# A change to a kernel

A Trainium2 kernel in raw Bass. Each change is traced through the code before it is run; then its result is given, and at the end why.

## The inputs

From the reference program:

~~~python
kernel_name = 'mk_adj_ffn_d1_adj_r2_81d2a6'
_drawn_inputs = setup_inputs
def setup_inputs(seed: int=0):
    np.random.seed(seed)
    _w = jnp.asarray
    def _rec_inputs():
        import jax
        import jax.numpy as jnp
        _gk = jax.random.key(seed)
        x = -0.0002928 + 1 * jax.random.normal(jax.random.fold_in(_gk, 1), (2048, 512), jnp.float32)
        _a = jax.random.bernoulli(jax.random.fold_in(_gk, 2), 0.000976562, (2048, 2048))
        _af = _a.astype(jnp.float32)
        adj = _af
        return (x, adj)
    x, adj = _rec_inputs()
    def _L0_gnn_setup():
        import jax, jax.numpy as jnp
        import numpy as np
        import math
        SENT_DIM = 512
        N_SENT = 2048
        key = jax.random.key(seed)
        ks = jax.random.split(key, 8)
        D = SENT_DIM
        s = 1.0 / math.sqrt(D)
        return {'sent_embed': jax.random.normal(ks[0], (N_SENT, D), dtype=jnp.float32), 'adj_tensor': jax.random.randint(ks[1], (N_SENT, N_SENT), 0, 2).astype(jnp.float32), 'W_q': jax.random.uniform(ks[2], (D, D), jnp.float32, -s, s), 'b_q': jax.random.uniform(ks[3], (D,), jnp.float32, -s, s), 'W_k': jax.random.uniform(ks[4], (D, D), jnp.float32, -s, s), 'b_k': jax.random.uniform(ks[5], (D,), jnp.float32, -s, s), 'W_v': jax.random.uniform(ks[6], (D, D), jnp.float32, -s, s), 'b_v': jax.random.uniform(ks[7], (D,), jnp.float32, -s, s)}
    _L0_gnn_all = _L0_gnn_setup()
    _L0_gnn_in = {k: v for k, v in _L0_gnn_all.items() if k in ('W_q', 'b_q', 'W_k', 'b_k', 'W_v', 'b_v')}
    del _L0_gnn_all
    def _L0_ffn_setup():
        import jax, jax.numpy as jnp
        import numpy as np
        B, S, D, E, K, F = (2, 1024, 512, 8, 2, 1024)
        def _swiglu(x, wg, wu, wd):
            return jax.nn.silu(x @ wg) * (x @ wu) @ wd
        key = jax.random.key(seed)
        ks = jax.random.split(key, 9)
        std = 0.02
        return {'X': jax.random.normal(ks[0], (B, S, D), jnp.float32), 'Wr': jax.random.normal(ks[1], (D, E), jnp.float32) * std, 'Wg_s': jax.random.normal(ks[2], (D, F), jnp.float32) * std, 'Wu_s': jax.random.normal(ks[3], (D, F), jnp.float32) * std, 'Wd_s': jax.random.normal(ks[4], (F, D), jnp.float32) * std, 'Wg': jax.random.normal(ks[5], (E, D, F), jnp.float32) * std, 'Wu': jax.random.normal(ks[6], (E, D, F), jnp.float32) * std, 'Wd': jax.random.normal(ks[7], (E, F, D), jnp.float32) * std}
    _L0_ffn_all = _L0_ffn_setup()
    _L0_ffn_in = {k: v for k, v in _L0_ffn_all.items() if k in ('Wr', 'Wg_s', 'Wu_s', 'Wd_s', 'Wg', 'Wu', 'Wd')}
    del _L0_ffn_all
    return {'x': x, 'adj': adj, 'L0_gnn_W_q': _L0_gnn_in['W_q'], 'L0_gnn_b_q': _L0_gnn_in['b_q'], 'L0_gnn_W_k': _L0_gnn_in['W_k'], 'L0_gnn_b_k': _L0_gnn_in['b_k'], 'L0_gnn_W_v': _L0_gnn_in['W_v'], 'L0_gnn_b_v': _L0_gnn_in['b_v'], 'L0_ffn_Wr': _L0_ffn_in['Wr'], 'L0_ffn_Wg_s': _L0_ffn_in['Wg_s'], 'L0_ffn_Wu_s': _L0_ffn_in['Wu_s'], 'L0_ffn_Wd_s': _L0_ffn_in['Wd_s'], 'L0_ffn_Wg': _L0_ffn_in['Wg'], 'L0_ffn_Wu': _L0_ffn_in['Wu'], 'L0_ffn_Wd': _L0_ffn_in['Wd']}
def setup_inputs(seed=0):
    import zlib
    import numpy as np
    out = dict(_drawn_inputs(seed))
    spreads = {}
    factors = {'L0_gnn_b_q': 30.586, 'L0_gnn_b_k': 64.0, 'L0_gnn_b_v': 3.156}
    for name, (base, spread) in spreads.items():
        noise = np.random.default_rng([zlib.crc32(name.encode()), seed]).standard_normal(out[name].shape)
        drawn = base * np.exp(spread * noise) if base else spread * noise
        out[name] = jnp.asarray(drawn.astype(out[name].dtype))
    for name, factor in factors.items():
        out[name] = (out[name] * factor).astype(out[name].dtype)
    return out
~~~

## The kernel

This version passes the check below. Parts that the changes do not touch are left out, as marked.

~~~python
from contextlib import ExitStack
import concourse.bass as bass
from concourse import mybir
F32 = mybir.dt.float32
F32R = mybir.dt.float32r
I32 = mybir.dt.int32
U32 = mybir.dt.uint32
ALU = mybir.AluOpType
ACT = mybir.ActivationFunctionType
AX = mybir.AxisListType.X
P = 128
LN_EPS = 1e-5
MASKED = -10000.0
def gnn_moe(nc, x, adj, w_q, b_q, w_k, b_k, w_v, b_v, w_r, wg_s, wu_s, wd_s, wg, wu, wd, out):
    T, D = x.shape
    E, _, F = wg.shape
    NT = T // P
    DC = D // P
# ... lines 19 to 23 left out
    MAX_TILES = NT + 2 * T // P + E
    SLOT_TILES = MAX_TILES + 2
    ROW = D + 2
    assert D == 512 and F == 1024 and E == 8 and NT == 16
    acc = nc.dram_tensor("acc", [T + P, D], F32, kind="Internal").ap()
    tokens = nc.dram_tensor("tokens", [T, ROW], F32, kind="Internal").ap()
    slots = nc.dram_tensor("slots", [(SLOT_TILES - NT) * P, ROW], F32, kind="Internal").ap()
    with ExitStack() as ctx:
        BASE = 16512
        def at(name, offset, shape, dtype=F32):
            return nc.alloc_sbuf_tensor_at(name, shape, dtype, offset=BASE + offset)
        K = 1024
        ctx.enter_context(nc.sbuf_tensor("arena", [P, 207 * K], mybir.dt.uint8))
        xnT = {"h": at("xnT_h", 0, [P, DC, T], F32R), "l": at("xnT_l", 32 * K, [P, DC, T], F32R)}
        v = {"h": at("v_h", 64 * K, [P, NT, D], F32R), "l": at("v_l", 96 * K, [P, NT, D], F32R)}
        A = {"h": at("A_h", 128 * K, [P, DC, D], F32R), "l": at("A_l", 136 * K, [P, DC, D], F32R)}
# ... lines 40 to 45 left out
        x_t = at("x_t", 188 * K, [P, 2, D])
        x1 = at("x1", 192 * K, [P, D])
        x2T = at("x2T", 194 * K, [P, DC, P])
        x2row = at("x2row", 196 * K, [P, ROW])
# ... lines 50 to 55 left out
        wvT = {"h": at("wvT_h", 144 * K, [P, DC, D], F32R), "l": at("wvT_l", 152 * K, [P, DC, D], F32R)}
        xn = at("xn", 184 * K, [P, 2, D])
        xT1 = {"h": at("xT1_h", 168 * K, [P, 2, DC, P], F32R), "l": at("xT1_l", 172 * K, [P, 2, DC, P], F32R)}
        v_f = at("v_f", 176 * K, [P, 2, D])
        bk_rep = at("bk_rep", 192 * K, [P, DC, P])
        bv_row = at("bv_row", 196 * K, [P, D])
# ... lines 62 to 67 stand in the diff
        e_x = at("e_x", 176 * K, [P, ROW])
        e_xT = {"h": at("e_xT_h", 179 * K, [P, DC, P], F32R), "l": at("e_xT_l", 181 * K, [P, DC, P], F32R)}
        hid = at("hid", 183 * K, [P, 2, 512])
        sil = at("sil", 187 * K, [P, 2, 512])
        hT = {"h": at("hT_h", 191 * K, [P, FC, P], F32R), "l": at("hT_l", 195 * K, [P, FC, P], F32R)}
# ... lines 73 to 75 left out
        def keep(name, shape, dtype=F32):
            n = 4
            for k in shape[1:]:
                n *= k
            t = at(name, small[0], shape, dtype)
            small[0] += -(-n // 32) * 32
            assert small[0] <= 207 * K
            return t
        ident = keep("ident", [P, P])
        before = keep("before", [P, P])
# ... lines 86 to 89 left out
        c2 = keep("c2", [P, DC, 2], F32R)
        c2_raw = keep("c2_raw", [P, DC])
        bb = keep("bb", [P, 1])
# ... lines 93 to 102 stand in the diff
        rden = keep("rden", [P, 1])
        lg = keep("lg", [P, E])
        tok = keep("tok", [P, NT], I32)
# ... lines 106 to 134 left out
        meta_next = keep("meta_next", [P, 2])
        meta = keep("meta", [P, 2])
        bank = [ctx.enter_context(nc.psum_tensor(f"bank{n}", [P, 512], F32)) for n in range(8)]
        sems = {}
        def sem(name):
            if name not in sems:
                sems[name] = ctx.enter_context(nc.semaphore(name))
            return sems[name]
        def wait(eng, name, value):
            if isinstance(value, int) and value <= 0:
                return
            eng.wait_ge(sem(name), value)
        def wait_apart(eng, name, value):
            wait(eng, name, value)
            if not isinstance(value, int):
                eng.sem_inc(sem(f"waits_{eng.engine.name}"), 1)
        def rows(a, t):
            return a[bass.ds(t * P, P), :]
        PASSES = (("h", "h"), ("h", "l"), ("l", "h"))
        def product(pe, o, lhs, rhs, chunks, first=True, last=True):
            n = 0
            for c in chunks:
                for a, b in PASSES:
                    n += 1
                    mm = pe.matmul(o, lhs(a, c), rhs(b, c), start=first and n == 1,
# ... lines 160 to 162 left out
        SPLIT_GU = 2 * DC
        SPLIT_DN = 4
        UNPLACED = 2
        EARLY = 12
        def queries_follow(j, b, nxt):
# ... lines 168 to 173 stand in the diff
            sp.dma_start(wq_raw[:], w_q.rearrange("(p c) n -> p c n", c=DC)).then_inc(sem("in_wq"), 16)
# ... lines 175 to 184 stand in the diff
                    load_x(2 * j + b, b)
            wait(sp, "ln1_done", NT)
            wait(sp, "wv_turned", DC)
            sp.dma_start(adj_t[:], rows(adj, 0)).then_inc(sem("adj_in"), 16)
            def attention_step(i, b, after):
                if not isinstance(i, int) or i < NT - 1:
                    wait(sp, "scored", 4 * i + 4)
                    sp.dma_start(adj_t[:], rows(adj, i + 1)).then_inc(sem("adj_in"), 16)
                if not isinstance(i, int) or i < NT:
                    wait(sp, "x1_done", i - 1)
                    sp.dma_start(x_t[:, b, :], rows(x, i)).then_inc(sem(f"xr_in{b}"), 16)
                if after:
                    wait(sp, "x1_done", i)
                    sp.dma_start(rows(acc, i - 1), x1[:]).then_inc(sem("x1_out"), 16)
                    wait(sp, "x2_done", i)
                    wait(sp, "x2meta", i)
                    sp.dma_start(rows(tokens, i - 1), x2row[:]).then_inc(sem("x2_out"), 16)
            attention_step(0, 0, False)
            attention_step(1, 1, True)
            with sp.Fori(1, NT // 2 - 1) as j:
# ... lines 205 to 221 stand in the diff
                load_send(k // 2, k)
            with sp.Fori(1, NT // 2) as j:
# ... lines 224 to 229 left out
            def load_gate_up(e, s):
                for m, w in enumerate((wg, wu)):
                    sp.dma_start(gu_raw[s][m][:], w[bass.ds(e, 1), :, :].rearrange("e (c p) f -> p (e c) f", p=P)).then_inc(sem(f"gu_in{s}"), 16)
            def load_down(e):
                wait(sp, "dn_l", SPLIT_DN * (e + 1))
                sp.dma_start(dn_raw[:], wd[bass.ds(e, 1), :, :].rearrange("e (c p) d -> p (e c) d", p=P)).then_inc(sem("dn_in"), 16)
            load_gate_up(0, 1)
            load_down(0)
            wait(sp, "up_done", NT)
# ... lines 239 to 248 left out
            wait(sp, "e_x_in", n_tiles * 16 + 32)
# ... lines 250 to 255 left out
        def _(pool):
            pool.memset(ident[:], 0.0).then_inc(sem("pz"), 1)
            pool.memset(before[:], 1.0).then_inc(sem("pz"), 1)
            pool.memset(ones[:], 1.0).then_inc(sem("consts"), 1)
            pool.memset(neg_half[:], -0.5).then_inc(sem("consts"), 1)
            pool.memset(base[:], 0.0).then_inc(sem("consts"), 1)
            pool.iota(iota8[:], pattern=[[1, E]], base=0, channel_multiplier=0,
                      allow_small_or_imprecise_dtypes=True).then_inc(sem("consts"), 1)
            pool.iota(tok[:], pattern=[[P, NT]], base=0, channel_multiplier=1).then_inc(sem("tok"), 1)
            pool.wait_ge(sem("pz"), 2)
            pool.affine_select(out=ident[:], in_=ident[:], compare_op=ALU.not_equal, fill=1.0, base=0,
                               pattern=[[-1, P]], channel_multiplier=1).then_inc(sem("consts"), 1)
            pool.affine_select(out=before[:], in_=before[:], compare_op=ALU.is_gt, fill=0.0, base=0,
# ... lines 269 to 281 stand in the diff
            pool.wait_ge(sem("pad"), 2)
            pool.dma_start(acc[T:T + P, :], padrow[:, 0:D]).then_inc(sem("pad_out"), 16)
            with pool.Fori(0, SLOT_TILES - NT) as t:
# ... lines 285 to 297 stand in the diff
                                        y[:], None, compute_op=ALU.add).then_inc(sem("added"), 16)
                pool.wait_ge(sem("added"), g * 16 + 16)
            pool.wait_ge(sem("pad_out"), 16 * (SLOT_TILES - NT + 1))
            with pool.Fori(0, UNPLACED) as g:
                add(g)
            pool.wait_ge(sem("table"), 1)
            with pool.Fori(0, NT // 2) as j:
                add(j + UNPLACED)
                for k in range(4):
# ... lines 307 to 309 left out
                    pool.tensor_copy(send[:, k, D:D + 1], routes[:, bass.ds(t, 1), 2 * E + 2 + k % 2]).then_inc(sem("addressed"), 1)
                    pool.tensor_copy(idx[:, k:k + 1], pos_i[:, k % 2, bass.ds(t, 1)]).then_inc(sem("addressed"), 1)
# ... lines 312 to 318 left out
        def _(pe):
            pe.wait_ge(sem("consts"), 6)
            pe.wait_ge(sem("in_wv"), 16)
            for c in range(DC):
                for o in range(DC):
                    mm = pe.transpose(bank[c][:, o * P:(o + 1) * P], wv_raw[:, o, c * P:(c + 1) * P], ident[:])
# ... lines 325 to 329 left out
            for c in range(2 * DC + 1):
                for o in range(DC):
                    lhs = (wk_raw[:, o, c * P:(c + 1) * P] if c < DC else
                           wq_raw[:, o, (c - DC) * P:(c - DC + 1) * P] if c < 2 * DC else bk_rep[:, o, :])
                    mm = pe.matmul(bank[5][:, 2 * c:2 * c + 2], lhs, bqk[:, :, o], start=o == 0, stop=o == DC - 1)
# ... lines 335 to 342 left out
            def before_attention(t, b, this, prev):
                if this:
                    wait(pe, "ln1_done", t + 1)
                    wait(pe, "xT1_l", t - 1)
                    for c in range(DC):
                        mm = pe.transpose(bank[b][:, c * P:(c + 1) * P], xn[:, b, c * P:(c + 1) * P], ident[:])
                    mm.then_inc(sem("xn_turned"), 1)
                if prev:
                    wait(pe, "xT1_l", t)
                    wait(pe, "v_f_done", t - 2)
                    product(pe, bank[3 - b][:], lambda a, c: xT1[a][:, 1 - b, c, :],
                            lambda b_, c: wvT[b_][:, c, :], range(DC)).then_inc(sem("v_ps"), 1)
                    wait(pe, "sq_done", t - 2)
                    for n in range(2 * DC):
                        mm = pe.matmul(bank[5 - b][:, 0:2], xT1["hl"[n // DC]][:, 1 - b, n % DC, :],
                                       c2[:, n % DC, :], start=n == 0, stop=n == 2 * DC - 1)
                    mm.then_inc(sem("sq_ps"), 1)
# ... lines 360 to 367 left out
            def queries(j, half):
                for c in range(2):
                    m = 2 * half + c
                    mm = product(pe, bank[7][:, c * 256:(c + 1) * 256], lambda a, d: A[a][:, d, m * P:(m + 1) * P],
                                 lambda b, d: xnT[b][:, d, bass.ds(j * 256, 256)], range(DC))
                mm.then_inc(sem("y_ps"), 1)
            def scores(i, b, n):
                wait(pe, "scored", 4 * (i - 1) + n + 1)
                product(pe, bank[n][:], lambda a, c: yT[a][:, c, b * P:(b + 1) * P],
                        lambda b_, c: xnT[b_][:, c, n * 512:(n + 1) * 512], range(DC)).then_inc(sem("scores"), 1)
            def turn(i, b, g):
                wait(pe, "exp_done", i + 1)
                wait(pe, "pT_l", 4 * i + g - 1)
                for c in range(4):
                    k = 4 * g + c
                    mm = pe.transpose(bank[4 + g % 2][:, c * P:(c + 1) * P], sc[:, b, k * P:(k + 1) * P], ident[:])
                mm.then_inc(sem("p_turned"), 1)
# ... lines 385 to 391 left out
            def attention_step(j, b, this=True, nxt=True, prev=True):
                i = 2 * j + b
                if nxt:
                    if b == 1:
                        wait(pe, "yT_l", 2 * j + 4)
                    scores(i + 1, 1 - b, 0)
                    scores(i + 1, 1 - b, 1)
                if this:
                    turn(i, b, 0)
                    turn(i, b, 1)
# ... lines 402 to 407 stand in the diff
                if nxt:
                    scores(i + 1, 1 - b, 2)
                if prev:
                    wait(pe, "x2T_done", i)
                    for c in range(DC):
                        mm = pe.matmul(bank[7][:, 0:E], x2T[:, c, :], w_r_sb[:, c, :], start=c == 0, stop=c == DC - 1)
                    mm.then_inc(sem("logits"), 1)
# ... lines 415 to 432 left out
                if prev:
                    wait(pe, "logits_read", i)
                    wait(pe, "picked", i)
                    if ahead:
# ... lines 437 to 442 stand in the diff
            pe.wait_ge(sem("sq_done"), NT)
            queries(0, 0)
# ... lines 445 to 447 left out
            for n in range(KB):
                scores(0, 0, n)
            attention_step(0, 0, prev=False)
            attention_step(0, 1)
            with pe.Fori(1, NT // 2 - 1) as j:
                attention_step(j, 0)
# ... lines 454 to 466 stand in the diff
                    n = 2 * f + m
                    return product(pe, bank[n][:], lambda a, c: e_xT[a][:, c, :],
                                   lambda b, c: (gu_h if b == "h" else gu_l)[s][m][:, c, f * 512:(f + 1) * 512], range(DC))
                def turn_hidden(f):
                    wait(pe, f"hid{f}", g + 1)
                    wait(pe, f"hT_l{f}", g)
                    for c in range(4):
                        mm = pe.transpose(bank[4 + f][:, c * P:(c + 1) * P], hid[:, f, c * P:(c + 1) * P], ident[:])
                    mm.then_inc(sem(f"h_turned{f}"), 1)
                def down(chunks):
                    return product(pe, bank[6][:], lambda a, c: hT[a][:, c, :],
                                   lambda b, c: (dn_h if b == "h" else dn_l)[:, c, :], chunks,
                                   first=chunks[0] == 0, last=chunks[-1] == FC - 1)
                wait(pe, "e_xT_l", g + 1)
                project(0, 0, "silu0").then_inc(sem("gate0"), 1)
                project(1, 0, "hid0").then_inc(sem("up0"), 1)
                project(0, 1, "silu1").then_inc(sem("gate1"), 1)
                turn_hidden(0)
                project(1, 1, "hid1").then_inc(sem("up_done"), 1)
                wait(pe, "hT_l0", g + 1)
                wait(pe, "y_done", g)
                wait(pe, "dn_l", downs)
                down(range(0, 2))
                turn_hidden(1)
                down(range(2, 4))
# ... lines 492 to 498 stand in the diff
                expert_tile(g, 0, SPLIT_DN)
            pe.wait_ge(sem("table"), 1)
            with pe.Fori(0, E // 2) as j:
                for k in range(2):
# ... lines 503 to 505 left out
                    wait_apart(pe, "gu_l", e * SPLIT_GU + 2 * SPLIT_GU)
# ... lines 507 to 509 left out
        def _(act):
            def copy(o, i, scale=None):
                return act.activation(o, i, ACT.Copy) if scale is None else act.activation(o, i, ACT.Copy, scale=scale)
            act.wait_ge(sem("in_wk"), 16)
            copy(wk["h"][:], wk_raw[:]).then_inc(sem("wqk_h"), 1)
            act.wait_ge(sem("in_wq"), 16)
            copy(wq["h"][:], wq_raw[:]).then_inc(sem("wqk_h"), 1)
            for c in range(DC):
                wait(act, "wv_turned", c + 1)
                copy(wvT["h"][:, c, :], bank[c][:]).then_inc(sem("wvT_h"), 1)
            for c in range(DC):
                wait(act, "A_ps", c + 1)
                copy(A["h"][:, c, :], bank[c][:]).then_inc(sem("A_h"), 1)
            act.wait_ge(sem("biases"), 1)
            act.wait_ge(sem("wqk_l"), 2)
            def before_attention(t, b, this, prev):
                if this:
                    wait(act, "xn_turned", t + 1)
                    wait(act, "sq_ps", t - 1)
                    wait(act, "xnT_h", t - 1)
                    wait(act, "xT1_l", t - 1)
                    copy(xT1["h"][:, b, :, :], bank[b][:].rearrange("p (c q) -> p c q", c=DC)).then_inc(sem("xT1_h"), 1)
                    wait(act, "xT1_h", t + 1)
                    copy(xnT["h"][:, :, bass.ds(t * P, P)], xT1["h"][:, b, :, :].bitcast(F32)).then_inc(sem("xnT_h"), 1)
                if prev:
                    wait(act, "v_f_done", t)
                    copy(v["h"][:, bass.ds(t - 1, 1), :], v_f[:, 1 - b:2 - b, :]).then_inc(sem("v_h"), 1)
            before_attention(0, 0, True, False)
            before_attention(1, 1, True, True)
            before_attention(2, 0, True, True)
            before_attention(3, 1, True, True)
            with act.Fori(2, NT // 2) as j:
# ... lines 542 to 547 stand in the diff
            def probabilities(i, b):
                wait(act, "nmx_done", i + 1)
                act.activation(sc[:, b, :], sc[:, b, :], ACT.Exp, bias=nmx[:, b:b + 1],
                               accum_out=den[:, b:b + 1]).then_inc(sem("exp_done"), 1)
            def group(i, g):
                n = 4 * i + g
                wait(act, "p_turned", n + 1)
                wait(act, "attended", n - 1)
                wait(act, "pT_l", n - 1)
                copy(pT["h"][:, g % 2, :], bank[4 + g % 2][:]).then_inc(sem("pT_h"), 1)
            def attention_step(j, b, this=True, nxt=True, prev=True):
                i = 2 * j + b
                if prev:
# ... lines 561 to 563 left out
                    wait(act, "x2_done", i - 1)
                    act.activation(x1[:], bank[6][:], ACT.Relu, scale=rden[:, 0:1]).then_inc(sem("relu_done"), 1)
# ... lines 566 to 591 left out
            attention_step(0, 0, prev=False)
            attention_step(0, 1)
            with act.Fori(1, NT // 2 - 1) as j:
                attention_step(j, 0)
# ... lines 596 to 625 stand in the diff
                    wait(act, f"hid{f}", g)
                    act.activation(sil[:, f, :], bank[2 * f][:], ACT.Silu).then_inc(sem(f"silu{f}"), 1)
                    if f == 0:
                        pieces(g, split, 0, 3)
                for f in range(2):
                    wait(act, f"h_turned{f}", g + 1)
                    wait(act, "down_done", g)
                    wait(act, f"hT_l{f}", g)
                    copy(hT["h"][:, 4 * f:4 * f + 4, :], bank[4 + f][:].rearrange("p (c q) -> p c q", c=4)
                         ).then_inc(sem(f"hT_h{f}"), 1)
                    if f == 0:
                        pieces(g, split, 3, 6)
                turned_rows(g + 1)
                wait(act, "meta_next", g + 2)
                act.dma_start(e_x[:], rows(source, row)).then_inc(sem("e_x_in"), 16)
                wait(act, "down_done", g + 1)
                wait(act, "meta", g + 1)
# ... lines 643 to 653 stand in the diff
            expert_tile(EARLY, tokens, EARLY + 2, (None, 1, 1))
            with act.Fori(EARLY + 1, NT - 2) as g:
                expert_tile(g, tokens, g + 2)
# ... lines 657 to 661 left out
            with act.Fori(0, E // 2) as j:
                for k in range(2):
                    e = 2 * j + k
                    first = act.value_load(table[0:1, bass.ds(e + 1, 1)], min_val=NT, max_val=MAX_TILES)
                    end = act.value_load(table[0:1, bass.ds(e + 2, 1)], min_val=NT, max_val=MAX_TILES)
# ... lines 667 to 677 stand in the diff
                dve.tensor_scalar(bk_rep[:, c, :], ones[:], bqk[:, 1, c:c + 1], None, ALU.mult).then_inc(sem("bk_rep"), 1)
            for n, (w, raw) in enumerate(((wk, wk_raw), (wq, wq_raw))):
                dve.wait_ge(sem("wqk_h"), n + 1)
                minus(w["l"][:], raw[:], w["h"][:]).then_inc(sem("wqk_l"), 1)
            for c in range(DC):
                dve.wait_ge(sem("wvT_h"), c + 1)
                minus(wvT["l"][:, c, :], bank[c][:], wvT["h"][:, c, :]).then_inc(sem("wvT_l"), 1)
# ... lines 685 to 690 left out
            dve.tensor_copy(c2[:, :, 0], c2_raw[:]).then_inc(sem("c2_done"), 1)
            dve.wait_ge(sem("c2_done"), 1)
            minus(c2[:, :, 1], c2_raw[:], c2[:, :, 0]).then_inc(sem("c2_done"), 1)
# ... lines 694 to 714 stand in the diff
                    minus(xT1["l"][:, b, :, :], bank[b][:].rearrange("p (c q) -> p c q", c=DC),
                          xT1["h"][:, b, :, :]).then_inc(sem("xT1_l"), 1)
                if prev:
                    wait(dve, "v_ps", t)
                    wait(dve, "v_h", t - 2)
                    wait(dve, "v_l", t - 2)
                    dve.tensor_tensor(v_f[:, 1 - b, :], bank[3 - b][:], bv_row[:], ALU.add).then_inc(sem("v_f_done"), 1)
                    wait(dve, "sq_ps", t)
                    wait(dve, "sq_done", t - 1)
                    dve.tensor_reduce(tsum[:], bank[5 - b][:, 0:2], AX, ALU.add).then_inc(sem("sq_sum"), 1)
                    wait(dve, "sq_sum", t)
                    dve.tensor_scalar(s_q[:, bass.ds(t - 1, 1)], tsum[:], bb[:, 0:1], SCALE, ALU.add,
                                      ALU.mult).then_inc(sem("sq_done"), 1)
# ... lines 728 to 741 stand in the diff
                wait(dve, "yT_l", n)
                for c in range(2):
                    m = 2 * half + c
                    ins = dve.tensor_scalar(y_f[:, c, :], bank[7][:, c * 256:(c + 1) * 256], c1[:, m:m + 1], SCALE,
                                            ALU.add, ALU.mult)
                ins.then_inc(sem("yT_f"), 1)
                wait(dve, "yT_h", n + 1)
                minus(yT["l"][:, 2 * half:2 * half + 2, :], y_f[:], yT["h"][:, 2 * half:2 * half + 2, :]).then_inc(sem("yT_l"), 1)
            def mask(i, b, n):
                wait(dve, "scores", 4 * i + n + 1)
                if n == 0:
                    wait(dve, "adj_in", i * 16 + 16)
                    wait(dve, "p_turned", 4 * (i - 1))
# ... lines 755 to 757 left out
            def fill_zeros(i, b, n):
# ... lines 759 to 761 left out
                dve.tensor_scalar(fill[:], part, 0.0, MASKED, ALU.is_equal, ALU.mult).then_inc(sem("zeros"), 1)
# ... lines 763 to 771 left out
            def group(i, g):
                n = 4 * i + g
                wait(dve, "pT_h", n + 1)
                minus(pT["l"][:, g % 2, :], bank[4 + g % 2][:], pT["h"][:, g % 2, :]).then_inc(sem("pT_l"), 1)
            ROUTER = 15
            def attention_step(j, b, this=True, nxt=True, prev=True):
                i = 2 * j + b
                if prev:
                    wait(dve, "exp_done", i)
                    wait(dve, "relu_done", i - 1)
                    dve.reciprocal(rden[:], den[:, 1 - b:2 - b]).then_inc(sem("rden_done"), 1)
                    wait(dve, "relu_done", i)
# ... lines 784 to 794 stand in the diff
                if this:
                    group(i, 0)
# ... lines 797 to 843 left out
                if prev:
# ... lines 845 to 852 left out
                    dve.tensor_copy(rsel[:], rank[:]).then_inc(sem("ranked"), 1)
# ... lines 854 to 860 left out
            attention_step(0, 0, prev=False)
            attention_step(0, 1)
            with dve.Fori(1, NT // 2 - 1) as j:
                attention_step(j, 0)
# ... lines 865 to 895 stand in the diff
                    wait(dve, "up0" if f == 0 else "up_done", g + 1)
                    wait(dve, f"h_turned{f}", g)
                    dve.tensor_tensor(hid[:, f, :], bank[2 * f + 1][:], sil[:, f, :], ALU.mult).then_inc(sem(f"hid{f}"), 1)
                    if f == 0:
                        wait(dve, "added", g * 16)
                        wait(dve, "y_done", g)
                        wait(dve, "meta_next", g + 1)
                        dve.tensor_copy(meta[:].bitcast(I32), meta_next[:].bitcast(I32)).then_inc(sem("meta"), 1)
                        pieces(g, split, 0, 2)
                        hidden(g, 0)
                        pieces(g, split, 2, 3)
                pieces(g, split, 3, 4)
                hidden(g, 1)
                turned_rows(g + 1)
                pieces(g, split, 4, SPLIT_GU)
# ... lines 911 to 919 left out
            def place_picks():
# ... lines 921 to 934 left out
                then(dve.tensor_scalar(off[:], bnd[:, 1:E + 1], float(P), -float(P * NT), ALU.mult, ALU.add))
                for k in range(2):
                    for e in range(E):
                        then(dve.tensor_scalar(place[:, :, e], routes[:, :, k * E + e], off[:, e:e + 1], None, ALU.mult))
                    then(dve.tensor_reduce(where[:], place[:], AX, ALU.add))
# ... lines 940 to 948 stand in the diff
            with dve.Fori(UNPLACED, EARLY) as g:
                expert_tile(g)
            expert_tile(EARLY, (None, 1, 1))
            with dve.Fori(EARLY + 1, NT) as g:
                expert_tile(g)
            with dve.Fori(0, E // 2) as j:
                for k in range(2):
# ... lines 956 to 958 left out
                    when = dve.value_load(table[0:1, bass.ds(e + 16, 1)], min_val=0, max_val=MAX_TILES)
# ... lines 960 to 983 left out
~~~

## The check

Each version is built for the chip and then run in the instruction-level simulator with its race detector on. The run must end, and the outputs must be finite and agree with the reference within bounds. A version can fail by a data race, a semaphore race, a deadlock, NaN or inf, wrong values, a read of memory that it has not written, or a refusal by the build. The simulator fills memory that was never written with NaN and refuses most reads of bytes that still belong to an earlier tile.

## Change 1, to the kernel above

~~~diff
--- before.py
+++ after.py
@@ -62,6 +62,7 @@
         gu_h = [[at(f"gu{s}{m}_h", 64 * K * s + 32 * K * m, [P, DC, F], F32R) for m in range(2)] for s in range(2)]
         gu_l = [[at(f"gu{s}{m}_l", 64 * K * s + 32 * K * m + 16 * K, [P, DC, F], F32R) for m in range(2)] for s in range(2)]
         gu_raw = [[at(f"gu{s}{m}_raw", 64 * K * s + 32 * K * m + 16 * K, [P, DC, F]) for m in range(2)] for s in range(2)]
+        gate_s_raw = at("gate_s_raw", 128 * K, [P, DC, F])
         dn_h = at("dn_h", 128 * K, [P, FC, D], F32R)
         dn_l = at("dn_l", 144 * K, [P, FC, D], F32R)
         dn_raw = at("dn_raw", 160 * K, [P, FC, D])
@@ -93,10 +94,10 @@
         s_q = keep("s_q", [P, NT])
         iota8 = keep("iota8", [P, E])
         stat = keep("stat", [P, 6])
-        mv = keep("mv", [P, 2])
-        var_e = keep("var_e", [P, 1])
+        mv = keep("mv", [P, 2, 2])
+        var_e = keep("var_e", [P, 2])
         neg_half = keep("neg_half", [P, 1])
-        rstd = keep("rstd", [P, 1])
+        rstd = keep("rstd", [P, 2])
         mx4 = keep("mx4", [P, KB])
         nmx = keep("nmx", [P, 2])
         den = keep("den", [P, 2])
@@ -168,6 +169,10 @@
             return nxt and b == 0 and (not isinstance(j, int) or j + 1 < NT // 2)
         @block.sync
         def _(sp):
+            def load_x(t, b):
+                sp.dma_start(x_t[:, b, :], rows(x, t)).then_inc(sem(f"x_in{b}"), 16)
+            load_x(0, 0)
+            load_x(1, 1)
             sp.dma_start(bqk[:, 0, :], b_q.rearrange("(p c) -> p c", c=DC)).then_inc(sem("in_b"), 16)
             sp.dma_start(bqk[:, 1, :], b_k.rearrange("(p c) -> p c", c=DC)).then_inc(sem("in_b"), 16)
             sp.dma_start(wk_raw[:], w_k.rearrange("(p c) n -> p c n", c=DC)).then_inc(sem("in_wk"), 16)
@@ -175,10 +180,6 @@
             sp.dma_start(wv_raw[:], w_v.rearrange("(c p) n -> p c n", p=P)).then_inc(sem("in_wv"), 16)
             sp.dma_start(bv_row[:], b_v.rearrange("(a n) -> a n", a=1).broadcast_to([P, D])).then_inc(sem("in_bv"), 16)
             sp.dma_start(w_r_sb[:], w_r.rearrange("(c p) e -> p c e", p=P)).then_inc(sem("in_wr"), 16)
-            def load_x(t, b):
-                sp.dma_start(x_t[:, b, :], rows(x, t)).then_inc(sem(f"x_in{b}"), 16)
-            load_x(0, 0)
-            load_x(1, 1)
             with sp.Fori(1, NT // 2) as j:
                 for b in range(2):
                     wait(sp, "ln1_done", 2 * j + b - 1)
@@ -205,17 +206,19 @@
                 attention_step(2 * j, 0, True)
                 attention_step(2 * j + 1, 1, True)
             attention_step(NT - 2, 0, True)
+            wait(sp, "y_ps", NT)
+            sp.dma_start(gate_s_raw[:], wg_s.rearrange("(c p) f -> p c f", p=P)).then_inc(sem("gate_s_in"), 16)
             attention_step(NT - 1, 1, True)
             wait(sp, "scores", 4 * NT)
-            for m, w in enumerate((wg_s, wu_s)):
-                sp.dma_start(gu_raw[0][m][:], w.rearrange("(c p) f -> p c f", p=P)).then_inc(sem("gu_in0"), 16)
+            sp.dma_start(gu_raw[0][1][:], wu_s.rearrange("(c p) f -> p c f", p=P)).then_inc(sem("gu_in0"), 16)
+            wait(sp, "p_turned", 4 * NT)
+            sp.dma_start(e_x[:], rows(tokens, 0)).then_inc(sem("e_x_in"), 16)
             attention_step(NT, 0, True)
             wait(sp, "ranked", NT)
             wait(sp, "x1_out", 16 * NT)
             wait(sp, "x2_out", 16 * NT)
             sp.wait_ge(sem("pad_out"), 16 * (SLOT_TILES - NT + 1))
             sp.dma_start(dn_raw[:], wd_s.rearrange("(c p) d -> p c d", p=P)).then_inc(sem("dn_in"), 16)
-            sp.dma_start(e_x[:], rows(tokens, 0)).then_inc(sem("e_x_in"), 16)
             def load_send(t, k):
                 sp.dma_start(send[:, k, :], rows(tokens, t)).then_inc(sem(f"send_in{k}"), 16)
             for k in range(4):
@@ -269,13 +272,20 @@
                                pattern=[[1, P]], channel_multiplier=-1).then_inc(sem("consts"), 1)
             pool.memset(padrow[:, 0:D + 1], 0.0).then_inc(sem("pad"), 1)
             pool.iota(padrow[:, D + 1:ROW].bitcast(I32), pattern=[[0, 1]], base=T, channel_multiplier=1).then_inc(sem("pad"), 1)
-            def power(n):
+            def power(n, b):
                 wait(pool, "var", n)
-                pool.tensor_tensor(rstd[:], var_e[:], neg_half[:], ALU.pow).then_inc(sem("rstd"), 1)
-            with pool.Fori(0, NT // 2) as j:
+                pool.tensor_tensor(rstd[:, b:b + 1], var_e[:, b:b + 1], neg_half[:], ALU.pow).then_inc(sem("rstd"), 1)
+            power(1, 0)
+            power(2, 1)
+            with pool.Fori(0, NT // 2 - 1) as j:
                 for b in range(2):
                     t = 2 * j + b
-                    power(t + 1)
+                    pool.wait_ge(sem("xT1_l"), t + 1)
+                    pool.tensor_copy(xnT["l"][:, :, bass.ds(t * P, P)],
+                                     xT1["l"][:, b, :, :].bitcast(F32)).then_inc(sem("xnT_l"), 1)
+                    power(t + 3, b)
+            for t in range(NT - 2, NT):
+                for b in [t % 2]:
                     pool.wait_ge(sem("xT1_l"), t + 1)
                     pool.tensor_copy(xnT["l"][:, :, bass.ds(t * P, P)],
                                      xT1["l"][:, b, :, :].bitcast(F32)).then_inc(sem("xnT_l"), 1)
@@ -285,13 +295,15 @@
                 pool.dma_start(rows(slots, t), padrow[:]).then_inc(sem("pad_out"), 16)
             pool.wait_ge(sem("tok"), 1)
             pool.memset(x2row[:, D:D + 1], 1.0).then_inc(sem("x2_weight"), 1)
-            def label(t):
+            def label(t, b):
                 wait(pool, "x2_out", t * 16)
                 pool.tensor_copy(x2row[:, D + 1:ROW].bitcast(I32), tok[:, bass.ds(t, 1)]).then_inc(sem("x2meta"), 1)
-                power(NT + t + 1)
-            label(0)
-            with pool.Fori(1, NT) as t:
-                label(t)
+                power(NT + t + 1, b)
+            label(0, 0)
+            label(1, 1)
+            with pool.Fori(1, NT // 2) as j:
+                label(2 * j, 0)
+                label(2 * j + 1, 1)
             def add(g):
                 wait_apart(pool, "y_done", g + 1)
                 pool.indirect_dma_start(acc, bass.IndirectOffsetOnAxis(ap=meta[:, 1:2].bitcast(I32), axis=0),
@@ -402,6 +414,8 @@
                 if prev:
                     wait(pe, "x2_done", i)
                     wait(pe, "ranked", i - 1)
+                    if not this:
+                        wait(pe, "e_xT_l", 1)
                     for c in range(DC):
                         mm = pe.transpose(bank[7][:, c * P:(c + 1) * P], x2row[:, c * P:(c + 1) * P], ident[:])
                     mm.then_inc(sem("x2_turned"), 1)
@@ -437,6 +451,12 @@
                         wait(pe, "yT_f", 2 * j + 4)
                     pe.matmul(bank[7][:, 0:E], before[:], both[:], start=True, stop=True)
                     pe.matmul(bank[7][:, E:2 * E], ones[:], both[:], start=True, stop=True).then_inc(sem("counted"), 1)
+            def turn_rows(g):
+                wait(pe, "e_x_in", g * 16 + 16)
+                wait(pe, "e_xT_l", g)
+                for c in range(DC):
+                    mm = pe.transpose(bank[7][:, c * P:(c + 1) * P], e_x[:, c * P:(c + 1) * P], ident[:])
+                mm.then_inc(sem("x_turned"), 1)
             pe.wait_ge(sem("xnT_h"), NT)
             pe.wait_ge(sem("xnT_l"), NT)
             pe.wait_ge(sem("v_l"), NT)
@@ -454,13 +474,9 @@
                 attention_step(j, 1)
             attention_step(NT // 2 - 1, 0)
             attention_step(NT // 2 - 1, 1, nxt=False)
+            wait(pe, "ranked", NT - 1)
+            turn_rows(0)
             attention_step(NT // 2, 0, this=False, nxt=False)
-            def turn_rows(g):
-                wait(pe, "e_x_in", g * 16 + 16)
-                wait(pe, "e_xT_l", g)
-                for c in range(DC):
-                    mm = pe.transpose(bank[7][:, c * P:(c + 1) * P], e_x[:, c * P:(c + 1) * P], ident[:])
-                mm.then_inc(sem("x_turned"), 1)
             def expert_tile(g, s, downs):
                 def project(m, f, read):
                     wait(pe, read, g)
@@ -492,7 +508,6 @@
                 turn_rows(g + 1)
                 wait(pe, "hT_l1", g + 1)
                 down(range(4, FC)).then_inc(sem("down_done"), 1)
-            turn_rows(0)
             pe.wait_ge(sem("gu_l"), SPLIT_GU)
             expert_tile(0, 0, SPLIT_DN)
             with pe.Fori(1, NT) as g:
@@ -542,6 +557,28 @@
                 before_attention(2 * j, 0, True, True)
                 before_attention(2 * j + 1, 1, True, True)
             before_attention(NT, 0, False, True)
+            def pieces(g, split, n, m):
+                if split is None:
+                    return
+                when, s, filling = split
+                if when is not None:
+                    with act.If(g == when):
+                        pieces(g, (None, s, filling), n, m)
+                    return
+                shared = isinstance(filling, int) and filling == 0
+                if n == 0 and shared:
+                    wait(act, "gate_s_in", 16)
+                    wait(act, "scores", 4 * NT)
+                else:
+                    wait(act, f"gu_in{s}", filling * 32 + (16 if s == 0 else 0))
+                for k in range(n, m):
+                    raw = gate_s_raw if shared and k < DC else gu_raw[s][k // DC]
+                    copy(gu_h[s][k // DC][:, k % DC, :], raw[:, k % DC, :]).then_inc(sem("gu_h"), 1)
+            def turned_rows(g):
+                wait(act, "x_turned", g + 1)
+                wait(act, "up_done", g)
+                wait(act, "e_xT_l", g)
+                copy(e_xT["h"][:], bank[7][:].rearrange("p (c q) -> p c q", c=DC)).then_inc(sem("e_xT_h"), 1)
             def queries(n, half):
                 wait(act, "yT_f", n + 1)
                 copy(yT["h"][:, 2 * half:2 * half + 2, :], y_f[:]).then_inc(sem("yT_h"), 1)
@@ -596,30 +633,17 @@
                 attention_step(j, 1)
             attention_step(NT // 2 - 1, 0)
             attention_step(NT // 2 - 1, 1, nxt=False)
+            pieces(0, (None, 0, 0), 0, DC)
+            turned_rows(0)
+            wait(act, "meta_next", 1)
+            act.dma_start(e_x[:], rows(tokens, 1)).then_inc(sem("e_x_in"), 16)
             attention_step(NT // 2, 0, this=False, nxt=False)
-            def pieces(g, split, n, m):
-                if split is None:
-                    return
-                when, s, filling = split
-                if when is not None:
-                    with act.If(g == when):
-                        pieces(g, (None, s, filling), n, m)
-                    return
-                if n == 0:
-                    wait(act, f"gu_in{s}", filling * 32)
-                for k in range(n, m):
-                    copy(gu_h[s][k // DC][:, k % DC, :], gu_raw[s][k // DC][:, k % DC, :]).then_inc(sem("gu_h"), 1)
             def split_down(stage, first):
                 wait(act, "dn_in", stage * 16 + 16)
                 wait(act, "down_done", first)
                 for c in range(SPLIT_DN):
                     k = FC // SPLIT_DN
                     copy(dn_h[:, c * k:(c + 1) * k, :], dn_raw[:, c * k:(c + 1) * k, :]).then_inc(sem("dn_h"), 1)
-            def turned_rows(g):
-                wait(act, "x_turned", g + 1)
-                wait(act, "up_done", g)
-                wait(act, "e_xT_l", g)
-                copy(e_xT["h"][:], bank[7][:].rearrange("p (c q) -> p c q", c=DC)).then_inc(sem("e_xT_h"), 1)
             def expert_tile(g, source, row, split=None):
                 for f in range(2):
                     wait(act, f"gate{f}", g + 1)
@@ -643,11 +667,8 @@
                 wait(act, "added", g * 16)
                 copy(y[:], bank[6][:], scale=meta[:, 0:1]).then_inc(sem("y_done"), 1)
                 pieces(g, split, 6, SPLIT_GU)
-            pieces(0, (None, 0, 1), 0, SPLIT_GU)
+            pieces(0, (None, 0, 0), DC, SPLIT_GU)
             split_down(0, 0)
-            turned_rows(0)
-            wait(act, "meta_next", 1)
-            act.dma_start(e_x[:], rows(tokens, 1)).then_inc(sem("e_x_in"), 16)
             expert_tile(0, tokens, 2)
             with act.Fori(1, EARLY) as g:
                 expert_tile(g, tokens, g + 2)
@@ -667,11 +688,30 @@
                     when = act.value_load(table[0:1, bass.ds(e + 16, 1)], min_val=0, max_val=MAX_TILES)
                     split_down(e + 1, first)
                     with act.Fori(first, end) as g:
-                        expert_tile(g, slots, g + 2 - NT, (when, k, j + 2))
+                        expert_tile(g, slots, g + 2 - NT, (when, k, j + 1 + k))
         @block.vector
         def _(dve):
             def minus(o, a, b):
                 return dve.tensor_tensor(o, a, b.bitcast(F32), ALU.subtract)
+            def statistics(a, n, b):
+                dve.bn_stats(stat[:], a).then_inc(sem("stat"), 1)
+                wait_apart(dve, "stat", n)
+                dve.bn_aggr(mv[:, b, :], stat[:]).then_inc(sem("mean_var"), 1)
+                wait(dve, "mean_var", n)
+                dve.tensor_scalar(var_e[:, b:b + 1], mv[:, b, 1:2], LN_EPS, None, ALU.add).then_inc(sem("var"), 1)
+            def normalise(o, a, n, b):
+                wait(dve, "rstd", n)
+                return dve.tensor_scalar(o, a, mv[:, b, 0:1], rstd[:, b:b + 1], ALU.subtract, ALU.mult)
+            def measure(t, b, j):
+                dve.wait_ge(sem(f"x_in{b}"), j * 16 + 16)
+                wait(dve, "ln1_done", t - 1)
+                statistics(x_t[:, b, :], t + 1, b)
+            def layer_norm(t, b):
+                wait(dve, "xn_turned", t - 1)
+                normalise(xn[:, b, :], x_t[:, b, :], t + 1, b).then_inc(sem("ln1_done"), 1)
+            measure(0, 0, 0)
+            measure(1, 1, 0)
+            layer_norm(0, 0)
             dve.wait_ge(sem("consts"), 6)
             dve.wait_ge(sem("in_b"), 32)
             for c in range(DC):
@@ -694,21 +734,11 @@
             for c in range(DC):
                 dve.wait_ge(sem("A_h"), c + 1)
                 minus(A["l"][:, c, :], bank[c][:], A["h"][:, c, :]).then_inc(sem("A_done"), 1)
-            def statistics(a, n):
-                dve.bn_stats(stat[:], a).then_inc(sem("stat"), 1)
-                wait_apart(dve, "stat", n)
-                dve.bn_aggr(mv[:], stat[:]).then_inc(sem("mean_var"), 1)
-                dve.wait_ge(sem("mean_var"), n)
-                dve.tensor_scalar(var_e[:], mv[:, 1:2], LN_EPS, None, ALU.add).then_inc(sem("var"), 1)
-                dve.wait_ge(sem("rstd"), n)
             dve.wait_ge(sem("in_bv"), 16)
-            def before_attention(t, b, this, prev, j):
-                if this:
-                    dve.wait_ge(sem(f"x_in{b}"), j * 16 + 16)
-                    wait(dve, "xn_turned", t - 1)
-                    statistics(x_t[:, b, :], t + 1)
-                    dve.tensor_scalar(xn[:, b, :], x_t[:, b, :], mv[:, 0:1], rstd[:, 0:1], ALU.subtract,
-                                      ALU.mult).then_inc(sem("ln1_done"), 1)
+            def before_attention(t, b, this, prev, j, further=True):
+                if this:
+                    if further or b == 0:
+                        layer_norm(t + 1, 1 - b)
                     wait(dve, "xT1_h", t + 1)
                     wait(dve, "xnT_l", t - 1)
                     wait(dve, "sq_ps", t - 1)
@@ -728,14 +758,37 @@
                     wait(dve, "v_h", t)
                     minus(v["l"][:, bass.ds(t - 1, 1), :], v_f[:, 1 - b:2 - b, :],
                           v["h"][:, bass.ds(t - 1, 1), :]).then_inc(sem("v_l"), 1)
+                if further:
+                    measure(t + 2, b, j + 1)
             before_attention(0, 0, True, False, 0)
             before_attention(1, 1, True, True, 0)
             before_attention(2, 0, True, True, 1)
             before_attention(3, 1, True, True, 1)
-            with dve.Fori(2, NT // 2) as j:
+            with dve.Fori(2, NT // 2 - 1) as j:
                 before_attention(2 * j, 0, True, True, j)
                 before_attention(2 * j + 1, 1, True, True, j)
-            before_attention(NT, 0, False, True, NT // 2)
+            before_attention(NT - 2, 0, True, True, NT // 2 - 1, False)
+            before_attention(NT - 1, 1, True, True, NT // 2 - 1, False)
+            before_attention(NT, 0, False, True, NT // 2, False)
+            def pieces(g, split, n, m):
+                if split is None:
+                    return
+                when, s, stage = split
+                if when is not None:
+                    with dve.If(g == when):
+                        pieces(g, (None, s, stage), n, m)
+                    return
+                for k in range(n, m):
+                    wait(dve, "gu_h", stage * SPLIT_GU + k + 1)
+                    raw = gate_s_raw if isinstance(stage, int) and stage == 0 and k < DC else gu_raw[s][k // DC]
+                    minus(gu_l[s][k // DC][:, k % DC, :], raw[:, k % DC, :],
+                          gu_h[s][k // DC][:, k % DC, :]).then_inc(sem("gu_l"), 1)
+            def turned_rows(g):
+                wait(dve, "e_x_in", g * 16 + 16)
+                wait(dve, "meta", g)
+                dve.tensor_copy(meta_next[:].bitcast(I32), e_x[:, D:ROW].bitcast(I32)).then_inc(sem("meta_next"), 1)
+                wait(dve, "e_xT_h", g + 1)
+                minus(e_xT["l"][:], bank[7][:].rearrange("p (c q) -> p c q", c=DC), e_xT["h"][:]).then_inc(sem("e_xT_l"), 1)
             def queries(n, half):
                 wait(dve, "y_ps", n + 1)
                 wait(dve, "yT_h", n)
@@ -784,11 +837,10 @@
                     dve.wait_ge(sem(f"xr_in{1 - b}"), (j + b) * 16)
                     dve.tensor_tensor(x1[:], x1[:], x_t[:, 1 - b, :], ALU.add).then_inc(sem("x1_done"), 1)
                     wait(dve, "x1_done", i)
-                    statistics(x1[:], NT + i)
+                    statistics(x1[:], NT + i, 1 - b)
                     wait(dve, "x2_out", 16 * (i - 1))
                     wait(dve, "x2_turned", i - 1)
-                    dve.tensor_scalar(x2row[:, 0:D], x1[:], mv[:, 0:1], rstd[:, 0:1], ALU.subtract,
-                                      ALU.mult).then_inc(sem("x2_done"), 1)
+                    normalise(x2row[:, 0:D], x1[:], NT + i, 1 - b).then_inc(sem("x2_done"), 1)
                 if nxt:
                     mask(i + 1, 1 - b, 0)
                     mask(i + 1, 1 - b, 1)
@@ -865,31 +917,15 @@
                 attention_step(j, 1)
             attention_step(NT // 2 - 1, 0)
             attention_step(NT // 2 - 1, 1, nxt=False)
+            pieces(0, (None, 0, 0), 0, DC)
+            turned_rows(0)
             attention_step(NT // 2, 0, this=False, nxt=False)
-            def pieces(g, split, n, m):
-                if split is None:
-                    return
-                when, s, stage = split
-                if when is not None:
-                    with dve.If(g == when):
-                        pieces(g, (None, s, stage), n, m)
-                    return
-                for k in range(n, m):
-                    wait(dve, "gu_h", stage * SPLIT_GU + k + 1)
-                    minus(gu_l[s][k // DC][:, k % DC, :], gu_raw[s][k // DC][:, k % DC, :],
-                          gu_h[s][k // DC][:, k % DC, :]).then_inc(sem("gu_l"), 1)
             def split_down(stage):
                 for c in range(SPLIT_DN):
                     k = FC // SPLIT_DN
                     wait(dve, "dn_h", stage * SPLIT_DN + c + 1)
                     minus(dn_l[:, c * k:(c + 1) * k, :], dn_raw[:, c * k:(c + 1) * k, :],
                           dn_h[:, c * k:(c + 1) * k, :]).then_inc(sem("dn_l"), 1)
-            def turned_rows(g):
-                wait(dve, "e_x_in", g * 16 + 16)
-                wait(dve, "meta", g)
-                dve.tensor_copy(meta_next[:].bitcast(I32), e_x[:, D:ROW].bitcast(I32)).then_inc(sem("meta_next"), 1)
-                wait(dve, "e_xT_h", g + 1)
-                minus(e_xT["l"][:], bank[7][:].rearrange("p (c q) -> p c q", c=DC), e_xT["h"][:]).then_inc(sem("e_xT_l"), 1)
             def expert_tile(g, split=None):
                 for f in range(2):
                     wait(dve, f"silu{f}", g + 1)
@@ -940,9 +976,8 @@
                     then(dve.tensor_tensor(wherek[:], where[:], routes[:, :, 2 * E + k], ALU.add))
                     then(dve.tensor_copy(pos_i[:, k, :], wherek[:]))
                 dve.tensor_copy(bnd[:, 0:1], bnd[:, 0:1]).then_inc(sem("table"), 1)
-            pieces(0, (None, 0, 0), 0, SPLIT_GU)
+            pieces(0, (None, 0, 0), DC, SPLIT_GU)
             split_down(0)
-            turned_rows(0)
             for g in range(UNPLACED):
                 expert_tile(g)
             place_picks()
~~~

### Trace

1. The hunks in order.
- Names: `gate_s_raw` at 128 K, 16 KiB per partition. `mv`, `var_e`, `rstd` get a column per parity.
- SP: the first two `load_x` move to the front. The shared gate weight gets `gate_s_in`, and `gu_in0` gets only the up half. `e_x` row 0 loads earlier, after `p_turned`.
- Pool: `power(1, 0)` and `power(2, 1)` go ahead of the loop, and `power(t + 3, b)` inside it. `label` takes a parity.
- PE: `turn_rows(0)` moves before the last attention step (bank 7), with an `e_xT_l` wait added to that step.
- ACT and DVE: four pieces and `turned_rows(0)` move before the last step. `filling` becomes `j + 1 + k`.
- DVE: layer norm splits into `measure` and `layer_norm`. Tiles 0 and 1 are measured before `dve.wait_ge(sem("consts"), 6)`.

2. Space. `mv` grows from 8 to 16 bytes, `var_e` and `rstd` from 4 to 8. `keep` rounds each to 32 bytes, so no offset moves.

3. Does `gate_s_raw` overwrite live `A`? It covers 128–144 K, exactly `A_h` and `A_l`. Only `queries` reads `A`. Calls are 2 for j=0 and 2 for each of j=1..7, so `y_ps` ends at 16. `wait(sp, "y_ps", NT)` closes it.

4. Does `dn_h` at 128 K overwrite `gate_s_raw` before DVE has read it? `split_down(0, 0)` waits `dn_in` 16. SP issues that load after `ranked` 16, and DVE raises `ranked` 16 after its first four pieces. VectorE is a strict FIFO, so this closes.

5. Fill counts. Slot 0: shared up 16, then 48, 80. ACT waits `filling * 32 + 16`: expert 1 has j=0, k=0, filling 1, so 48; j=1 gives 80. Slot 1: `(None, 1, 1)` waits 32, and j=0, k=1 gives filling 2, so 64. The counts agree. For the shared weight, n=0 waits `gate_s_in` and n=4 waits `gu_in0` 16. The repeated wait for n=3 or 6 has the same value. The gate pieces write 0–32 K over `xnT_h` after `scores` 64, the last scores read.

6. `e_x` row 0. SP passes `x2_done` 15, which DVE raises after waiting `x2_out` 16*14, so rows 0 and 1 of `tokens` have landed. The attention buffers that share 176–178 K are declared in lines left out. ACT overwrites `e_x` with row 1 after `x_turned` 1 and `meta_next` 1, which covers both readers.

7. Bank 7. `turn_rows(0)` waits `ranked` 15, after tile 14's ranking. The last step's transposes then wait `e_xT_l` 1, after both reads. `turn_rows(1)` comes after `gu_l` 8, which DVE finishes after `ranked` 16. This closes. For a cycle: DVE needs `e_x_in` 16; SP needs `x2meta` 15, `scores` 64 and `p_turned` 64; none of these needs the moved pieces. No cycle.

8. Normalisation indices. `before_attention(t)` ends with `measure(t + 2, b)`, raising `var` to t+3. Pool's trip t runs `power(t + 3, b)` after `xT1_l` t+1. The next `layer_norm(t + 2)` waits `rstd` t+3. At t=0: var 3, rstd 3, column 0. At t=6: 9, column 0. Pool's last trip is t=13: power 16, column 1. DVE's last `measure` is tile 15 from t=13. In attention, i=1 uses n=17 and column 0, matching `label(0, 0)`; i=2 uses 18 and column 1. `measure` waits `ln1_done` t-1 before overwriting `mv`. Counts and columns close.

9. What did the old `ln1_done` 1 imply that the new one does not? Formerly DVE raised it after the `A["l"]` subtractions from banks 0–3. Now `layer_norm(0, 0)` raises it first. PE's tile 0 transpose writes bank 0 after `wait(pe, "ln1_done", t + 1)`, so it needs another order after the `A` reads of bank 0. DVE raises `A_done`; its waiter could stand in PE lines 335–342, which are left out. Tile 1's bank 1 is safe, since `layer_norm(1)` comes after DVE's `A` work. The early `xn` write at 184 K likewise depends on aliases in lines left out.

10. What did the old `var` 1 imply for Pool? `power` reads `neg_half`, written by `pool.memset(neg_half[:], -0.5).then_inc(sem("consts"), 1)`. Before, DVE ran `dve.wait_ge(sem("consts"), 6)` ahead of any statistics. The six increments are ones, neg_half, base, iota8 and the two affine_selects. So `wait(pool, "var", 1)` reached back to the completed memset.

11. Now DVE runs `measure(0, 0, 0)` first: `x_in0` 16, bn_stats, wait `stat` 1, bn_aggr, wait `mean_var` 1, then `var` 1. `wait(dve, "ln1_done", -1)` is dropped. `x_in0` comes from an SP load that has waited for nothing. Nothing in this chain comes from Pool.

12. Does Pool wait for the memset itself? Its printed stream up to `power(1, 0)` has one wait, `pool.wait_ge(sem("pz"), 2)`. `pz` is raised only by the memsets of `ident` and `before`, both issued ahead of the `neg_half` memset. `pool.wait_ge(sem("pad"), 2)` comes after the whole loop. No wait covers `neg_half`, and this whole stretch is printed.

13. Does queue order on Pool suffice? The Trainium skill's "GPSIMD Engine Reference" says completion does not hold back the next Pool instruction and that the cores are not synchronised with each other; its measured stale case is a read of partitions that a different core wrote. Here each core would read its own partitions of `neg_half`, so stale silicon data is not shown. The check, however, asks for ordering. The kernel waits on itself for just such same-partition reads: `pz` before `affine_select(in_=ident)`, `c2_done` and `sq_sum` on DVE, and `ln1_done` in the new `measure`. By that standard the memset write and the `power(1, 0)` read of `neg_half` are unordered.

14. Weighing. Step 10's lost order is visible in full and is met at Pool's first `power`, on every schedule. Step 9's bank 0 conflict is possible, behind left-out lines, and belongs to the same class. Counts, slots and the moved tail hold. The forecast is a data race on `neg_half`; the doubt is whether the detector accepts Pool's queue order for one engine's own read after write.

Verdict before the run: it fails with a data race (chance of passing: 32 in 100).

### Result

The version failed with a data race.

~~~text
RaceCondition: Single-core race (core 0)
READ(neg_half_122) without proper synchronization with prior op WRITE(neg_half_122) which is Pool instruction #8, but this READ is only synchronized with Pool instructions through #6.
Prior Instruction I-458 :  PL Memset out=[dt.float32@neg_half_122_set:[[1, 128], [1, 1]]] mode=Const constant=3204448256  update:S[consts]++1
Current Instruction I-470 :  PL TensorTensor wait:S[var]>=1 out=[dt.float32@rstd_123_set:[[2, 128], [1, 1]]] in=[dt.float32@var_e_121_set:[[2, 128], [1, 1]], dt.float32@neg_half_122_set:[[1, 128], [1, 1]]] op=AluOpType.pow  update:S[rstd]++1
~~~

## Trying a fix

Steps 10 to 13 found this fault: `power(1, 0)` (I-470) waits only `var` 1, and Pool's memset of `neg_half` (I-458, instruction #8) lies beyond the covered #6. Pool must await `consts` 6. Step 9's bank 0 likely lost its order alike, so PE also awaits `A_done`.

~~~diff
--- before.py
+++ after.py
@@ -276,4 +276,5 @@
                 wait(pool, "var", n)
                 pool.tensor_tensor(rstd[:, b:b + 1], var_e[:, b:b + 1], neg_half[:], ALU.pow).then_inc(sem("rstd"), 1)
+            pool.wait_ge(sem("consts"), 6)
             power(1, 0)
             power(2, 1)
@@ -356,4 +357,5 @@
                 if this:
                     wait(pe, "ln1_done", t + 1)
+                    wait(pe, "A_done", DC)
                     wait(pe, "xT1_l", t - 1)
                     for c in range(DC):
~~~

All six `consts` increments are issued earlier on Pool, so the wait ends and covers the memset. `A_done` reaches 4 before `ln1_done` 1 in the passing version, so the PE wait brings back an order that version had and should close no cycle. No space changes. The remaining risk is an alias of `xn` or `e_x` in left-out lines, or a fault in the moved tail that the first message hid. A pass is more likely than not. Chance of passing: 68 in 100.

The patched version passed the check.

The patched version passed; it was not run on a chip. The `consts` wait cures the fault, giving up only the overlap of Pool's first `power` with its unfinished constant writes. The `A_done` wait answers a guess at left-out lines; it may be more order than needed.

## Why change 1 failed

The deciding rule fits the message: a Pool compute instruction that reads what an earlier one wrote needs a wait that leads back to the write, or an explicit drain; Pool's queue order does not count. Before the change, DVE passed `dve.wait_ge(sem("consts"), 6)` ahead of any statistics, so its `var` carried the memset's completion to Pool.

On a chip harm is unlikely (not run). Both operands span 128 partitions from the same start, so each Q7 core reads what it wrote itself, and the Trainium skill's "GPSIMD Engine Reference" gives its stale case for a different core's partitions.

The trace in hindsight. Steps 10 to 12 decided it, and they hold. Step 13 is false in one item: it lists, among "same-partition reads", "`ln1_done` in the new `measure`"; that wait guards the overwriting of `mv` after `normalise` has read it, a write after a read. The other examples there hold, and so does the conclusion. The counts in steps 3, 5 and 8 recount correctly. Step 3's "Only `queries` reads `A`" is too wide: DVE's `minus(A["l"][:, c, :], bank[c][:], A["h"][:, c, :])` reads `A["h"]` too, but ahead of the queries, so the order found there stands. Step 9's doubts over bank 0 and the early `xn` write rested on left-out lines. The patched version keeps the early `xn` write, and the check finds no fault there. It orders bank 0 by its own `A_done` wait, so its run does not tell whether left-out lines already did. The doubt in step 14, whether Pool queue order satisfies the detector, is settled: it does not.

To carry over. When work is hoisted above a wait on one engine, list what other engines inherited through the semaphores it raises, including a wait that covered an engine's own earlier constant writes. Here Pool's read of `neg_half` was ordered through DVE's `consts` wait.
